# Tail of the fused DLRM tower kernel: output layer and store of the last two MLP chunks

A Trainium2 kernel in raw Bass, reviewed for correctness before it was run.

## The reference

~~~python
import numpy as np
import jax
import jax.numpy as jnp
def _softmax(x, axis=-1):
    return jax.nn.softmax(x, axis=axis)
def _gelu(x):
    return jax.nn.gelu(x, approximate=True)
def _silu(x):
    return jax.nn.silu(x)
def _sigmoid(x):
    return jax.nn.sigmoid(x)
def _layernorm(x, axis=-1, eps=1e-05):
    m = jnp.mean(x, axis=axis, keepdims=True)
    v = jnp.var(x, axis=axis, keepdims=True)
    return (x - m) / jnp.sqrt(v + eps)
def _scatter_add(tgt, idx, src, axis=0):
    return tgt.at[idx].add(src)
def _segment_sum(src, seg, n):
    return jax.ops.segment_sum(src, seg, n)
kernel_name = 'mk_dlrm_tower_d1_rec_r8_dcca1a'
def setup_inputs(seed: int=0):
    np.random.seed(seed)
    _w = jnp.asarray
    def _rec_inputs():
        import jax
        import jax.numpy as jnp
        _tk = jax.random.key(seed)
        dense_ctx = jax.random.normal(jax.random.fold_in(_tk, 190), (1024, 16), jnp.float32)
        ids = jnp.stack([jax.random.randint(jax.random.fold_in(_tk, 200 + f), (1024,), 0, v, jnp.int32) for f, v in enumerate([12500, 1250, 12500, 125000, 12500, 1250, 1250, 1000, 1000, 1250, 12500, 12500, 125000, 125000, 1250, 12500, 12500, 125000, 1250, 1000, 1000, 125000, 125000, 125000, 125000, 1000, 12500, 125000, 12500, 1250, 125000, 1000])], axis=1)
        tbl_0 = 0.05 * jax.random.normal(jax.random.fold_in(_tk, 500 + 0), (12500, 16), jnp.float32)
        tbl_1 = 0.05 * jax.random.normal(jax.random.fold_in(_tk, 500 + 1), (1250, 16), jnp.float32)
        tbl_2 = 0.05 * jax.random.normal(jax.random.fold_in(_tk, 500 + 2), (12500, 16), jnp.float32)
        tbl_3 = 0.05 * jax.random.normal(jax.random.fold_in(_tk, 500 + 3), (125000, 16), jnp.float32)
        tbl_4 = 0.05 * jax.random.normal(jax.random.fold_in(_tk, 500 + 4), (12500, 16), jnp.float32)
        tbl_5 = 0.05 * jax.random.normal(jax.random.fold_in(_tk, 500 + 5), (1250, 16), jnp.float32)
        tbl_6 = 0.05 * jax.random.normal(jax.random.fold_in(_tk, 500 + 6), (1250, 16), jnp.float32)
        tbl_7 = 0.05 * jax.random.normal(jax.random.fold_in(_tk, 500 + 7), (1000, 16), jnp.float32)
        tbl_8 = 0.05 * jax.random.normal(jax.random.fold_in(_tk, 500 + 8), (1000, 16), jnp.float32)
        tbl_9 = 0.05 * jax.random.normal(jax.random.fold_in(_tk, 500 + 9), (1250, 16), jnp.float32)
        tbl_10 = 0.05 * jax.random.normal(jax.random.fold_in(_tk, 500 + 10), (12500, 16), jnp.float32)
        tbl_11 = 0.05 * jax.random.normal(jax.random.fold_in(_tk, 500 + 11), (12500, 16), jnp.float32)
        tbl_12 = 0.05 * jax.random.normal(jax.random.fold_in(_tk, 500 + 12), (125000, 16), jnp.float32)
        tbl_13 = 0.05 * jax.random.normal(jax.random.fold_in(_tk, 500 + 13), (125000, 16), jnp.float32)
        tbl_14 = 0.05 * jax.random.normal(jax.random.fold_in(_tk, 500 + 14), (1250, 16), jnp.float32)
        tbl_15 = 0.05 * jax.random.normal(jax.random.fold_in(_tk, 500 + 15), (12500, 16), jnp.float32)
        tbl_16 = 0.05 * jax.random.normal(jax.random.fold_in(_tk, 500 + 16), (12500, 16), jnp.float32)
        tbl_17 = 0.05 * jax.random.normal(jax.random.fold_in(_tk, 500 + 17), (125000, 16), jnp.float32)
        tbl_18 = 0.05 * jax.random.normal(jax.random.fold_in(_tk, 500 + 18), (1250, 16), jnp.float32)
        tbl_19 = 0.05 * jax.random.normal(jax.random.fold_in(_tk, 500 + 19), (1000, 16), jnp.float32)
        tbl_20 = 0.05 * jax.random.normal(jax.random.fold_in(_tk, 500 + 20), (1000, 16), jnp.float32)
        tbl_21 = 0.05 * jax.random.normal(jax.random.fold_in(_tk, 500 + 21), (125000, 16), jnp.float32)
        tbl_22 = 0.05 * jax.random.normal(jax.random.fold_in(_tk, 500 + 22), (125000, 16), jnp.float32)
        tbl_23 = 0.05 * jax.random.normal(jax.random.fold_in(_tk, 500 + 23), (125000, 16), jnp.float32)
        tbl_24 = 0.05 * jax.random.normal(jax.random.fold_in(_tk, 500 + 24), (125000, 16), jnp.float32)
        tbl_25 = 0.05 * jax.random.normal(jax.random.fold_in(_tk, 500 + 25), (1000, 16), jnp.float32)
        tbl_26 = 0.05 * jax.random.normal(jax.random.fold_in(_tk, 500 + 26), (12500, 16), jnp.float32)
        tbl_27 = 0.05 * jax.random.normal(jax.random.fold_in(_tk, 500 + 27), (125000, 16), jnp.float32)
        tbl_28 = 0.05 * jax.random.normal(jax.random.fold_in(_tk, 500 + 28), (12500, 16), jnp.float32)
        tbl_29 = 0.05 * jax.random.normal(jax.random.fold_in(_tk, 500 + 29), (1250, 16), jnp.float32)
        tbl_30 = 0.05 * jax.random.normal(jax.random.fold_in(_tk, 500 + 30), (125000, 16), jnp.float32)
        tbl_31 = 0.05 * jax.random.normal(jax.random.fold_in(_tk, 500 + 31), (1000, 16), jnp.float32)
        _rk = jax.random.fold_in(_tk, 7)
        W_top1 = 0.0693375 * jax.random.normal(jax.random.fold_in(_tk, 801), (208, 512), jnp.float32)
        W_top2 = 0.0441942 * jax.random.normal(jax.random.fold_in(_tk, 802), (512, 256), jnp.float32)
        W_top3 = 0.0625 * jax.random.normal(jax.random.fold_in(_tk, 803), (256, 1), jnp.float32)
        b_top1 = jnp.zeros((512,), jnp.float32)
        b_top2 = jnp.zeros((256,), jnp.float32)
        return (dense_ctx, ids, tbl_0, tbl_1, tbl_2, tbl_3, tbl_4, tbl_5, tbl_6, tbl_7, tbl_8, tbl_9, tbl_10, tbl_11, tbl_12, tbl_13, tbl_14, tbl_15, tbl_16, tbl_17, tbl_18, tbl_19, tbl_20, tbl_21, tbl_22, tbl_23, tbl_24, tbl_25, tbl_26, tbl_27, tbl_28, tbl_29, tbl_30, tbl_31, W_top1, b_top1, W_top2, b_top2, W_top3)
    dense_ctx, ids, tbl_0, tbl_1, tbl_2, tbl_3, tbl_4, tbl_5, tbl_6, tbl_7, tbl_8, tbl_9, tbl_10, tbl_11, tbl_12, tbl_13, tbl_14, tbl_15, tbl_16, tbl_17, tbl_18, tbl_19, tbl_20, tbl_21, tbl_22, tbl_23, tbl_24, tbl_25, tbl_26, tbl_27, tbl_28, tbl_29, tbl_30, tbl_31, W_top1, b_top1, W_top2, b_top2, W_top3 = _rec_inputs()
    def _L0_rec_setup():
        import jax, jax.numpy as jnp
        import numpy as np
        B, M, D = (2048, 32, 16)
        LAYERS = [64, 64, 64]
        key = jax.random.key(seed)
        ks = jax.random.split(key, 4)
        inp = {'embeddings': jax.random.normal(ks[0], (B, M, D), dtype=jnp.float32)}
        hk_1 = M
        for i, hk in enumerate(LAYERS):
            scale = (2.0 / (M * hk_1 + hk)) ** 0.5
            inp[f'W{i}'] = jax.random.normal(ks[i + 1], (M, hk_1, hk), dtype=jnp.float32) * scale
            hk_1 = hk
        return inp
    _L0_rec_all = _L0_rec_setup()
    _L0_rec_in = {k: v for k, v in _L0_rec_all.items() if k in ('W0', 'W1', 'W2')}
    del _L0_rec_all
    return {'dense_ctx': dense_ctx, 'ids': ids, 'tbl_0': tbl_0, 'tbl_1': tbl_1, 'tbl_2': tbl_2, 'tbl_3': tbl_3, 'tbl_4': tbl_4, 'tbl_5': tbl_5, 'tbl_6': tbl_6, 'tbl_7': tbl_7, 'tbl_8': tbl_8, 'tbl_9': tbl_9, 'tbl_10': tbl_10, 'tbl_11': tbl_11, 'tbl_12': tbl_12, 'tbl_13': tbl_13, 'tbl_14': tbl_14, 'tbl_15': tbl_15, 'tbl_16': tbl_16, 'tbl_17': tbl_17, 'tbl_18': tbl_18, 'tbl_19': tbl_19, 'tbl_20': tbl_20, 'tbl_21': tbl_21, 'tbl_22': tbl_22, 'tbl_23': tbl_23, 'tbl_24': tbl_24, 'tbl_25': tbl_25, 'tbl_26': tbl_26, 'tbl_27': tbl_27, 'tbl_28': tbl_28, 'tbl_29': tbl_29, 'tbl_30': tbl_30, 'tbl_31': tbl_31, 'W_top1': W_top1, 'b_top1': b_top1, 'W_top2': W_top2, 'b_top2': b_top2, 'W_top3': W_top3, 'L0_rec_W0': _L0_rec_in['W0'], 'L0_rec_W1': _L0_rec_in['W1'], 'L0_rec_W2': _L0_rec_in['W2']}
def reference(dense_ctx, ids, tbl_0, tbl_1, tbl_2, tbl_3, tbl_4, tbl_5, tbl_6, tbl_7, tbl_8, tbl_9, tbl_10, tbl_11, tbl_12, tbl_13, tbl_14, tbl_15, tbl_16, tbl_17, tbl_18, tbl_19, tbl_20, tbl_21, tbl_22, tbl_23, tbl_24, tbl_25, tbl_26, tbl_27, tbl_28, tbl_29, tbl_30, tbl_31, W_top1, b_top1, W_top2, b_top2, W_top3, L0_rec_W0, L0_rec_W1, L0_rec_W2):
    import jax
    import jax.numpy as jnp
    def _L0_rec_ref(embeddings, W0, W1, W2):
        import jax, jax.numpy as jnp
        import numpy as np
        B, M, D = (2048, 32, 16)
        LAYERS = [64, 64, 64]
        x0 = embeddings
        xk = x0
        outs = []
        for W in (W0, W1, W2):
            xk = jax.nn.relu(jnp.einsum('bmd,bhd,mhk->bkd', x0, xk, W))
            outs.append(jnp.sum(xk, axis=2))
        return jnp.concatenate(outs, axis=1)
    e = jnp.stack([tbl_0[ids[:, 0]], tbl_1[ids[:, 1]], tbl_2[ids[:, 2]], tbl_3[ids[:, 3]], tbl_4[ids[:, 4]], tbl_5[ids[:, 5]], tbl_6[ids[:, 6]], tbl_7[ids[:, 7]], tbl_8[ids[:, 8]], tbl_9[ids[:, 9]], tbl_10[ids[:, 10]], tbl_11[ids[:, 11]], tbl_12[ids[:, 12]], tbl_13[ids[:, 13]], tbl_14[ids[:, 14]], tbl_15[ids[:, 15]], tbl_16[ids[:, 16]], tbl_17[ids[:, 17]], tbl_18[ids[:, 18]], tbl_19[ids[:, 19]], tbl_20[ids[:, 20]], tbl_21[ids[:, 21]], tbl_22[ids[:, 22]], tbl_23[ids[:, 23]], tbl_24[ids[:, 24]], tbl_25[ids[:, 25]], tbl_26[ids[:, 26]], tbl_27[ids[:, 27]], tbl_28[ids[:, 28]], tbl_29[ids[:, 29]], tbl_30[ids[:, 30]], tbl_31[ids[:, 31]]], axis=1)
    z = _L0_rec_ref(e, L0_rec_W0, L0_rec_W1, L0_rec_W2)
    z = z.reshape(z.shape[0], -1)
    h = jnp.concatenate([z, dense_ctx], axis=1)
    h = jnp.maximum(h @ W_top1 + b_top1, 0.0)
    h = jnp.maximum(h @ W_top2 + b_top2, 0.0)
    y = h @ W_top3
    return y
_drawn_inputs = setup_inputs
def setup_inputs(seed=0):
    import zlib
    import numpy as np
    out = dict(_drawn_inputs(seed))
    spreads = {'b_top1': (0.0, 2.0), 'b_top2': (0.0, 0.8)}
    factors = {'tbl_0': 8.0,
     'tbl_1': 8.0,
     'tbl_2': 8.0,
     'tbl_3': 8.0,
     'tbl_4': 8.0,
     'tbl_5': 8.0,
     'tbl_6': 8.0,
     'tbl_7': 8.0,
     'tbl_8': 8.0,
     'tbl_9': 8.0,
     'tbl_10': 8.0,
     'tbl_11': 8.0,
     'tbl_12': 8.0,
     'tbl_13': 8.0,
     'tbl_14': 8.0,
     'tbl_15': 8.0,
     'tbl_16': 8.0,
     'tbl_17': 8.0,
     'tbl_18': 8.0,
     'tbl_19': 8.0,
     'tbl_20': 8.0,
     'tbl_21': 8.0,
     'tbl_22': 8.0,
     'tbl_23': 8.0,
     'tbl_24': 8.0,
     'tbl_25': 8.0,
     'tbl_26': 8.0,
     'tbl_27': 8.0,
     'tbl_28': 8.0,
     'tbl_29': 8.0,
     'tbl_30': 8.0,
     'tbl_31': 8.0,
     'L0_rec_W0': 3.626,
     'L0_rec_W1': 8.0,
     'L0_rec_W2': 8.0,
     'dense_ctx': 7.609}
    for name, (base, spread) in spreads.items():
        noise = np.random.default_rng([zlib.crc32(name.encode()), seed]).standard_normal(out[name].shape)
        drawn = base * np.exp(spread * noise) if base else spread * noise
        out[name] = jnp.asarray(drawn.astype(out[name].dtype))
    for name, factor in factors.items():
        out[name] = (out[name] * factor).astype(out[name].dtype)
    return out
~~~

## The kernel before

This version passed the check below.

~~~python
from contextlib import ExitStack
from itertools import islice
import concourse.bass as bass
from concourse import mybir
F32 = mybir.dt.float32
I32 = mybir.dt.int32
ALU = mybir.AluOpType
ACT = mybir.ActivationFunctionType
AX_X = mybir.AxisListType.X
P = 128
BATCH = 1024
FIELDS = 32
DIM = 16
MAPS = 64
DENSE = 16
HID1, HID2 = 512, 256
ROWS = [12500, 1250, 12500, 125000, 12500, 1250, 1250, 1000, 1000, 1250, 12500, 12500, 125000, 125000, 1250,
        12500, 12500, 125000, 1250, 1000, 1000, 125000, 125000, 125000, 125000, 1000, 12500, 125000, 12500,
        1250, 125000, 1000]
COLS = BATCH * DIM
HALF = 512
PAIR = 2 * HALF
ROWS_OF = [32, 32] + [64] * 15
STEPS = len(ROWS_OF)
FIRST_ROW = [sum(ROWS_OF[:s]) for s in range(STEPS + 1)]
QUART = P // FIELDS
GATHERS_OF = [n // QUART for n in ROWS_OF]
GATHERS = max(GATHERS_OF)
TILES = FIELDS * MAPS // P
SHIFT = [13, 14, 15, 16] + list(range(1, 13))
LOW = 4
GROUP = 2
BLOCK = 2 * PAIR
X0_ROWS = FIELDS + max(SHIFT)
RING_COLUMNS = 24 * PAIR
RING = 4
POOL_RING = 4
POOL_OF = {0: (0, 0), 2: (2, 3), STEPS - 2: (5, 4), STEPS - 1: (5, 4)}
POOL_COUNT = [POOL_OF.get(s, (3, 3)) for s in range(STEPS)]
POOL_BEFORE = {0: [], 2: [3, 5], 3: [2, 3, 5], 4: [2, 3, 4, 5], 5: [2, 3, 4, 5, 5]}
GATHERED_FIRST = 34
GATHERS_AFTER = {1: [1, 1, 8], 2: [1, 1, 4]}
MORE_GATHERS = {(1, 1): [0, 0, 10], (1, 2): [0, 0, 4], (2, 1): [1, 11], (2, 2): [1, 1, 3]}
AHEAD = {0: (12, 16)}
def width(s):
    return DIM * ROWS_OF[s]
def half(s):
    return width(s) // 2
def pool_tiles(s, l):
    return list(range(TILES - POOL_COUNT[s][l - 1], TILES)) if l else []
def groups_of(s, l):
    tiles = list(range(TILES - POOL_COUNT[s][l - 1])) if l else list(range(LOW))
    return [tiles[i:i + GROUP] for i in range(0, len(tiles), GROUP)]
STAGES = [(0, 0)] + [x for s in range(STEPS) for x in ((s, 1), (s + 1, 0), (s, 2)) if x[0] < STEPS]
NUMBER = {x: n for n, x in enumerate(STAGES)}
def before(x):
    return sum(len(groups_of(*y)) for y in STAGES[:NUMBER[x]])
def after(x):
    return before(x) + len(groups_of(*x))
def pool_before(x):
    return sum(len(pool_tiles(*y)) for y in STAGES[:NUMBER[x]])
def pool_after(x):
    return pool_before(x) + len(pool_tiles(*x))
LAST = STEPS - 1
CHUNKS = [(0, 3)] + [(s, s + 2) for s in range(3, STEPS, 2)]
FINAL = len(CHUNKS) - 1
FIRST, SECOND, THIRD = range(3)
PIECES = {}
for c, (_, end) in enumerate(CHUNKS[:FINAL]):
    for piece in (FIRST, SECOND, THIRD):
        if end + piece < LAST:
            PIECES.setdefault(end + piece, []).append((c, piece))
PIECES[LAST] = [(FINAL - 1, SECOND), (FINAL - 1, THIRD)]
GROUP_OF = {(FINAL - 1, THIRD): 3}
ORDER = [x for s in range(STEPS) for x in PIECES.get(s, [])]
CHUNK_ROWS = [FIRST_ROW[end] - FIRST_ROW[a] for a, end in CHUNKS]
CHUNK_B = max(CHUNK_ROWS)
def runs(c):
    a, end = CHUNKS[c]
    cuts = [a] + [s for s in range(a + 1, end) if ROWS_OF[s] != ROWS_OF[s - 1]] + [end]
    return list(zip(cuts, cuts[1:]))
def inputs_after(c):
    return sum(2 * 3 * len(runs(i)) for i in range(c + 1))
H1_TILES, H2_TILES = HID1 // P, HID2 // P
TAKEN = [H1_TILES, H2_TILES, 1]
def made_after(c, piece):
    return ORDER.index((c, piece)) + 1
def taken_after(c, piece):
    return sum(TAKEN[x[1]] for x in ORDER[:made_after(c, piece)])
MADE, TAKEN_ALL = len(ORDER), sum(TAKEN[piece] for _, piece in ORDER)
def taken_before(s):
    return sum(TAKEN[piece] for i in range(s) for _, piece in PIECES.get(i, []))
def summed2_after(s):
    return FIRST_ROW[min(s + 1, LAST)] // 2 + (2 if s == LAST else 0)
def copies_after(s, l):
    return 4 * sum(1 for i in range(s + 1) if pool_tiles(i, l + 1))
def first_column(s, j):
    return TILES * DIM * FIRST_ROW[s] + width(s) * j
def tile_columns(s, j, count=1):
    at = first_column(s, j) % RING_COLUMNS
    return slice(at, at + width(s) * count)
def moved(s):
    return BLOCK // width(s) if s > 0 else GROUP
def landed(s, j):
    return 16 * sum(1 for i in range(s % 2, s + 1, 2) if TILES // moved(i) > j // moved(s))
def last_in_place(s, j):
    a = first_column(s, j) - RING_COLUMNS
    found = [(i, t) for i in range(s + 1) for t in range(TILES)
             if a < first_column(i, t) + width(i) and first_column(i, t) < a + width(s) * moved(s)]
    by_pool = [x for x in found if x[1] in pool_tiles(x[0], 2)]
    by_vector = [x for x in found if x not in by_pool]
    return by_vector[-1:], by_pool[-1:]
def rows_at(s):
    return X0_ROWS * DIM * FIRST_ROW[s]
def cin_tower_kernel(nc, table, ids, id_offset, dense_t, w0_a, w0_b, w0_sq, w1, w2,
                     wt1_a, wt1_b, bt1, wt2, bt2, wt3, x0_rows, out):
    with ExitStack() as ctx:
        def sb(name, shape, dt=F32):
            return ctx.enter_context(nc.sbuf_tensor(name, shape, dt))
        def psum(name, shape):
            return ctx.enter_context(nc.psum_tensor(name, shape, F32))
        def sem(name):
            return ctx.enter_context(nc.semaphore(name))
        ids_sb = sb("ids_sb", [P, BATCH // QUART], I32)
        off_sb = sb("off_sb", [P, 1], I32)
        row_sb = sb("row_sb", [P, BATCH // QUART], I32)
        emb = sb("emb", [P, 2, GATHERS * DIM])
        w0s_sb = sb("w0s_sb", [P, LOW, MAPS])
        wsq_sb = sb("wsq_sb", [P, MAPS])
        w1_sb = sb("w1_sb", [P, TILES, MAPS])
        w2_sb = sb("w2_sb", [P, TILES, MAPS])
        x0g = sb("x0g", [P, PAIR])
        x0bc = sb("x0bc", [P, RING_COLUMNS])
        prod = sb("prod", [P, RING, GROUP, PAIR])
        squares = sb("squares", [P, PAIR])
        pool_prod = sb("pool_prod", [P, POOL_RING, PAIR])
        x1_sb = sb("x1_sb", [P, PAIR])
        x2_sb = sb("x2_sb", [P, PAIR])
        relu = sb("relu", [P, 3, HALF])
        spare = sb("spare", [P, HALF])
        z = sb("z", [P, 3, BATCH // 2])
        zt_a = sb("zt_a", [P, CHUNK_B])
        zt_b = sb("zt_b", [MAPS + DENSE, BATCH])
        wt1a_sb = sb("wt1a_sb", [P, HID1])
        wt1b_sb = sb("wt1b_sb", [MAPS + DENSE, HID1])
        wt2_sb = sb("wt2_sb", [P, H1_TILES, HID2])
        h1 = sb("h1", [P, H1_TILES, CHUNK_B])
        h2 = sb("h2", [P, H2_TILES, CHUNK_B])
        y_sb = sb("y_sb", [1, CHUNK_B])
        wt3_sb = sb("wt3_sb", [P, HID2 // P])
        bt1_sb = sb("bt1_sb", [P, HID1 // P])
        bt2_sb = sb("bt2_sb", [P, HID2 // P])
        w0a_in = pool_prod[:, 0, 0:LOW * MAPS].rearrange("p (t k) -> p t k", k=MAPS)
        w0b_in = pool_prod[:, 1, 0:LOW * MAPS].rearrange("p (t k) -> p t k", k=MAPS)
        wsq_in = pool_prod[:, 2, 0:MAPS]
        y_ps = [psum(f"y{i}_ps", [P, HALF]) for i in range(2)]
        x1_ps = psum("x1_ps", [P, 2, HALF])
        x2_ps = psum("x2_ps", [P, 2, HALF])
        x0g_ps = psum("x0g_ps", [P, 2, HALF])
        hidden1_ps = [x0g_ps[:, 0, CHUNK_B * j:CHUNK_B * (j + 1)] for j in range(H1_TILES)]
        hidden2_ps = [x0g_ps[:, 1, CHUNK_B * j:CHUNK_B * (j + 1)] for j in range(H2_TILES)]
        output_ps = x0g_ps[0:1, 1, CHUNK_B * H2_TILES:CHUNK_B * (H2_TILES + 1)]
        final_ps = [x0g_ps[:, 0, :], x0g_ps[:, 1, :], x1_ps[:, 0, :], x1_ps[:, 1, :]]
        ids_in = sem("ids_in")
        weights_in = sem("weights_in")
        mlp_in = sem("mlp_in")
        wt2_in = sem("wt2_in")
        rows_done = sem("rows_done")
        gathered = [sem(f"gathered{i}") for i in range(2)]
        scratch_out = [sem(f"scratch_out{i}") for i in range(2)]
        x0g_in = sem("x0g_in")
        bc_in = [[sem(f"bc_in{i}_{g}") for g in range(TILES // GROUP)] for i in range(2)]
        w0_ready = sem("w0_ready")
        x0g_placed = sem("x0g_placed")
        squared = sem("squared")
        squares_used = sem("squares_used")
        products = sem("products")
        products_used = sem("products_used")
        pool_products = sem("pool_products")
        pool_products_used = sem("pool_products_used")
        spread_done = [sem(f"spread{l}_done") for l in range(2)]
        copied = [sem(f"copied{l}") for l in range(2)]
        relu_done = [sem(f"relu{l}_done") for l in range(3)]
        summed = [sem(f"summed{l}") for l in range(3)]
        act_summed1 = sem("act_summed1")
        zt_ready = sem("zt_ready")
        zt_last = sem("zt_last")
        mlp_mm = sem("mlp_mm")
        mlp_act = sem("mlp_act")
        last_act = sem("last_act")
        last_dve = sem("last_dve")
        stored = sem("stored")
        def y_bank(x):
            return y_ps[NUMBER[x] % 2]
        block = ctx.enter_context(nc.Block())
        @block.sync
        def _(sp):
            def store_rows(s):
                turn, c = s % 2, DIM * GATHERS_OF[s]
                sp.wait_ge(gathered[turn], 16 * sum(GATHERS_OF[turn:s + 1:2]))
                for a, b in ((0, FIELDS), (FIELDS, X0_ROWS)):
                    rows = bass.AP(x0_rows.tensor, rows_at(s) + a * width(s), [[c, QUART * (b - a)], [1, c]])
                    sp.dma_start(rows, emb[0:QUART * (b - a), turn, 0:c]).then_inc(scratch_out[turn], 16)
            def load_x0g(s):
                sp.wait_ge(scratch_out[s % 2], 32 * (s // 2 + 1))
                if s > 0:
                    sp.wait_ge(x0g_placed, s)
                    sp.wait_ge(squared, s)
                rows = bass.AP(x0_rows.tensor, rows_at(s),
                               [[width(s), FIELDS], [QUART * width(s), QUART], [1, width(s)]])
                sp.dma_start(x0g[:, 0:width(s)], rows).then_inc(x0g_in, 16)
            def wait_free(s, j):
                by_vector, by_pool = last_in_place(s, j)
                for i, t in by_vector:
                    sp.wait_ge(products, before((i, 2)) + t // GROUP + 1)
                for i, t in by_pool:
                    sp.wait_ge(pool_products, pool_before((i, 2)) + pool_tiles(i, 2).index(t) + 1)
            def load_weights(s):
                for dst, src in {2: ((wt1a_sb[:], wt1_a), (zt_b[MAPS:, :], dense_t)),
                                 3: ((wt1b_sb[:], wt1_b), (wt3_sb[:], wt3), (bt1_sb[:], bt1), (bt2_sb[:], bt2))
                                 }.get(s, ()):
                    sp.dma_start(dst, src).then_inc(mlp_in, 16)
                if s == 4:
                    sp.dma_start(wt2_sb[:], wt2).then_inc(wt2_in, 16)
            def load_tiles(s):
                store_at, load_at = AHEAD.get(s, (TILES, TILES))
                for j in range(0, TILES + 1, moved(s)):
                    if s + 1 < STEPS:
                        if j == store_at:
                            store_rows(s + 1)
                        if j == load_at:
                            load_x0g(s + 1)
                    if j == TILES:
                        break
                    if j == TILES // 2:
                        load_weights(s)
                    wait_free(s, j)
                    rows = bass.AP(x0_rows.tensor, rows_at(s) + SHIFT[j] * width(s),
                                   [[width(s), FIELDS], [0, QUART], [1, width(s) * moved(s)]])
                    sp.dma_start(x0bc[:, tile_columns(s, j, moved(s))], rows
                                 ).then_inc(bc_in[s % 2][j // moved(s)], 16)
            sp.dma_start(ids_sb[:], ids).then_inc(ids_in, 16)
            sp.dma_start(off_sb[:], id_offset).then_inc(ids_in, 16)
            for dst, src in ((w0a_in, w0_a), (w0b_in, w0_b), (wsq_in, w0_sq), (w1_sb[:], w1), (w2_sb[:], w2)):
                sp.dma_start(dst, src).then_inc(weights_in, 16)
            store_rows(0)
            load_x0g(0)
            for s in range(STEPS):
                load_tiles(s)
            sp.wait_ge(stored, 16 * len(CHUNKS))
        @block.gpsimd
        def _(pool):
            all_gathers = iter([(s, n) for s in range(STEPS) for n in range(GATHERS_OF[s])])
            def gather(count):
                for s, n in islice(all_gathers, count):
                    turn, at = s % 2, FIRST_ROW[s] // QUART + n
                    if n == 0 and s >= 2:
                        pool.wait_ge(scratch_out[turn], 32 * (s // 2))
                    pool.indirect_dma_start(emb[:, turn, DIM * n:DIM * (n + 1)], None, table,
                                            bass.IndirectOffsetOnAxis(row_sb[:, at:at + 1], 0)
                                            ).then_inc(gathered[turn], 16)
            def layer(s, l, x):
                if not pool_tiles(s, l):
                    return
                gathers = MORE_GATHERS.get((s, l), GATHERS_AFTER[l])
                pool.wait_ge(copied[l - 1], copies_after(s, l - 1))
                for k, j in enumerate(pool_tiles(s, l)):
                    pool.wait_ge(bc_in[s % 2][j // moved(s)], landed(s, j))
                    n = pool_before((s, l)) + k
                    if n >= POOL_RING:
                        pool.wait_ge(pool_products_used, n - POOL_RING + 1)
                    pool.tensor_tensor(pool_prod[:, n % POOL_RING, 0:width(s)], x0bc[:, tile_columns(s, j)],
                                       x[:, 0:width(s)], ALU.mult).then_inc(pool_products, 1)
                    if k < len(gathers):
                        gather(gathers[k])
            pool.wait_ge(rows_done, 1)
            gather(GATHERS_OF[0])
            pool.wait_ge(rows_done, 2)
            gather(GATHERED_FIRST - GATHERS_OF[0])
            pool.wait_ge(w0_ready, 2)
            for s in range(STEPS):
                layer(s, 1, x1_sb)
                layer(s, 2, x2_sb)
        @block.vector
        def _(dve):
            def product(s, n, group, x, h=None):
                if n >= RING and h != 1:
                    dve.wait_ge(products_used, n - RING + 1)
                count = len(group)
                halves = slice(0, 2) if h is None else slice(h, h + 1)
                tiles = x0bc[:, tile_columns(s, group[0], count)].rearrange("p (t c) -> p t c", t=count)
                out, left = (t.rearrange("p t (h c) -> p t h c", h=2)[:, :, halves, :]
                             for t in (prod[:, n % RING, 0:count, 0:width(s)], tiles))
                right = x[:, halves, 0:half(s)].unsqueeze(1).to_broadcast(list(left.shape))
                made = dve.tensor_tensor(out, left, right, ALU.mult)
                if h != 0:
                    made.then_inc(products, 1)
            def layer0(s):
                dve.wait_ge(x0g_placed, s + 1)
                for g, group in enumerate(groups_of(s, 0)):
                    dve.wait_ge(bc_in[s % 2][group[0] // moved(s)], landed(s, group[0]))
                    product(s, before((s, 0)) + g, group, x0g_ps)
            def layer(s, l, x):
                for g, group in enumerate(groups_of(s, l)):
                    if l == 1:
                        dve.wait_ge(bc_in[s % 2][group[0] // moved(s)], landed(s, group[0]))
                    n = before((s, l)) + g
                    if g == 0:
                        for h in range(2):
                            dve.wait_ge(spread_done[l - 1], 4 * s + 2 * h + 2)
                            product(s, n, group, x, h)
                    else:
                        product(s, n, group, x)
            def sums(s, l):
                dve.wait_ge(relu_done[l], s + 1)
                dve.tensor_reduce(z[:, l, FIRST_ROW[s] // 2:FIRST_ROW[s + 1] // 2],
                                  relu[:, l, 0:half(s)].rearrange("p (b d) -> p b d", d=DIM), AX_X,
                                  ALU.add).then_inc(summed[l], 1)
            def last_sums():
                rows = ROWS_OF[LAST] // 4
                for part in range(2):
                    dve.wait_ge(relu_done[2], summed2_after(LAST) - 1 + part)
                    at = FIRST_ROW[LAST] // 2 + rows * part
                    dve.tensor_reduce(z[:, 2, at:at + rows],
                                      relu[:, 2, DIM * rows * part:DIM * rows * (part + 1)].rearrange(
                                          "p (b d) -> p b d", d=DIM), AX_X, ALU.add).then_inc(summed[2], 1)
            def last_hidden(h, j, bias, signal, ps):
                dve.wait_ge(mlp_mm, signal)
                dve.tensor_scalar(h[:, j, 0:CHUNK_ROWS[FINAL]], ps, bias, 0.0, ALU.add, ALU.max).then_inc(last_dve, 1)
            def last_chunk():
                n = CHUNK_ROWS[FINAL]
                for j in range(1, H1_TILES, 2):
                    last_hidden(h1, j, bt1_sb[:, j:j + 1], MADE + j + 1, final_ps[j][:, 0:n])
                last_hidden(h2, 1, bt2_sb[:, 1:2], MADE + H1_TILES + 2, final_ps[1][:, 0:n])
            def last_input():
                dve.wait_ge(summed[2], 2)
                for h in range(2):
                    rows = ROWS_OF[LAST] // 2
                    at = FIRST_ROW[LAST] + rows * h
                    dve.tensor_copy(zt_b[0:MAPS, at:at + rows],
                                    z[MAPS * h:MAPS * (h + 1), 2, FIRST_ROW[LAST] // 2:]).then_inc(zt_last, 1)
            dve.wait_ge(ids_in, 32)
            for cols in (slice(0, GATHERS_OF[0]), slice(GATHERS_OF[0], BATCH // QUART)):
                dve.tensor_tensor(row_sb[:, cols], ids_sb[:, cols],
                                  off_sb[:].to_broadcast([P, cols.stop - cols.start]), ALU.add).then_inc(rows_done, 1)
            dve.wait_ge(weights_in, 16 * 5)
            dve.tensor_tensor(w0s_sb[:], w0a_in, w0b_in, ALU.add).then_inc(w0_ready, 1)
            dve.tensor_scalar(wsq_sb[:], wsq_in, 1.0 / QUART, None, ALU.mult).then_inc(w0_ready, 1)
            layer0(0)
            for s in range(STEPS):
                layer(s, 1, x1_ps)
                if s < LAST:
                    layer0(s + 1)
                sums(s, 0)
                layer(s, 2, x2_ps)
            sums(LAST, 1)
            last_sums()
            last_input()
            last_chunk()
        @block.scalar
        def _(act):
            def place_x0g(s):
                act.wait_ge(x0g_in, 16 * (s + 1))
                if s > 0:
                    act.wait_ge(products, after((s - 1, 0)))
                taken = taken_before(s - 1)
                if taken > 0:
                    act.wait_ge(mlp_act, taken)
                act.activation(x0g_ps[:, :, 0:half(s)], x0g[:, 0:width(s)].rearrange("p (h c) -> p h c", h=2),
                               ACT.Copy).then_inc(x0g_placed, 1)
            def square(s):
                if s > 0:
                    act.wait_ge(squares_used, s)
                act.activation(squares[:, 0:width(s)], x0g[:, 0:width(s)], ACT.Square).then_inc(squared, 1)
            def finish(s, l, x=None, x_sb=None):
                ps = y_bank((s, l))
                act.wait_ge(products_used, after((s, l)))
                if x is not None:
                    for h in range(2):
                        for copy in range(2):
                            act.activation(x[MAPS * copy:MAPS * (copy + 1), h, 0:half(s)],
                                           ps[MAPS * h:MAPS * (h + 1), 0:half(s)], ACT.Relu
                                           ).then_inc(spread_done[l], 1)
                if l == 2 and s < LAST:
                    for b in range(ROWS_OF[s] // 2):
                        cols, at = slice(DIM * b, DIM * (b + 1)), FIRST_ROW[s] // 2 + b
                        act.activation(relu[:, l, cols], ps[:, cols], ACT.Relu,
                                       accum_out=z[:, l, at:at + 1]).then_inc(relu_done[l], 1)
                    return
                if s > 0 and l == 0:
                    act.wait_ge(summed[0], s)
                if s > 0 and l == 1:
                    act.wait_ge(act_summed1, s)
                if l == 2:
                    for part in range(2):
                        cols = slice(half(s) // 2 * part, half(s) // 2 * (part + 1))
                        act.activation(relu[:, l, cols], ps[:, cols], ACT.Relu).then_inc(relu_done[l], 1)
                    return
                act.activation(relu[:, l, 0:half(s)], ps[:, 0:half(s)], ACT.Relu).then_inc(relu_done[l], 1)
                if x is not None and pool_tiles(s, l + 1):
                    act.wait_ge(relu_done[l], s + 1)
                    for h in range(2):
                        for copy in range(2):
                            act.activation(x_sb[MAPS * copy:MAPS * (copy + 1), half(s) * h:half(s) * (h + 1)],
                                           relu[MAPS * h:MAPS * (h + 1), l, 0:half(s)], ACT.Copy
                                           ).then_inc(copied[l], 1)
            def sums1(s):
                act.wait_ge(relu_done[1], s + 1)
                for b in range(ROWS_OF[s] // 2):
                    cols, at = slice(DIM * b, DIM * (b + 1)), FIRST_ROW[s] // 2 + b
                    made = act.activation(spare[:, cols], relu[:, 1, cols], ACT.Copy, accum_out=z[:, 1, at:at + 1])
                made.then_inc(act_summed1, 1)
            def mlp_input(c, layers):
                first = FIRST_ROW[CHUNKS[c][0]]
                for l in layers:
                    if l == 2:
                        act.wait_ge(relu_done[2], summed2_after(min(CHUNKS[c][1], LAST) - 1))
                    elif l == 1:
                        act.wait_ge(act_summed1, min(CHUNKS[c][1], LAST))
                        if c == FINAL:
                            act.wait_ge(summed[1], 1)
                    else:
                        act.wait_ge(summed[l], CHUNKS[c][1])
                    for a, end in runs(c):
                        if l == 2:
                            end = min(end, LAST)
                        rows = slice(FIRST_ROW[a], FIRST_ROW[end])
                        dst = zt_b[0:MAPS, rows] if l == 2 else (
                            zt_a[MAPS * l:MAPS * (l + 1), rows.start - first:rows.stop - first])
                        dst = dst.rearrange("p (s h b) -> p s h b", s=end - a, h=2)
                        for h in range(2):
                            src = z[MAPS * h:MAPS * (h + 1), l, rows.start // 2:rows.stop // 2]
                            act.activation(dst[:, :, h, :], src.rearrange("p (s b) -> p s b", s=end - a),
                                           ACT.Copy).then_inc(zt_ready, 1)
            def hidden1(c, j, signal, ps):
                act.wait_ge(mlp_mm, signal)
                act.activation(h1[:, j, 0:CHUNK_ROWS[c]], ps, ACT.Relu, bias=bt1_sb[:, j:j + 1]).then_inc(mlp_act, 1)
            def hidden2(c, j, signal, ps):
                act.wait_ge(mlp_mm, signal)
                act.activation(h2[:, j, 0:CHUNK_ROWS[c]], ps, ACT.Relu, bias=bt2_sb[:, j:j + 1]).then_inc(mlp_act, 1)
            def output(c, signal, taken, ps):
                n, first = CHUNK_ROWS[c], FIRST_ROW[CHUNKS[c][0]]
                act.wait_ge(mlp_mm, signal)
                if c > 0:
                    act.wait_ge(stored, 16 * c)
                act.activation(y_sb[:, 0:n], ps, ACT.Copy).then_inc(mlp_act, 1)
                act.wait_ge(mlp_act, taken)
                act.dma_start(out[first:first + n, :].rearrange("b o -> o b"), y_sb[:, 0:n]).then_inc(stored, 16)
            def take(c, piece):
                n, signal = CHUNK_ROWS[c], made_after(c, piece)
                if piece == FIRST:
                    for j in range(H1_TILES):
                        hidden1(c, j, signal, hidden1_ps[j][:, 0:n])
                elif piece == SECOND:
                    for j in range(H2_TILES):
                        hidden2(c, j, signal, hidden2_ps[j][:, 0:n])
                else:
                    output(c, signal, taken_after(c, piece), output_ps[:, 0:n])
            def last_chunk():
                n = CHUNK_ROWS[FINAL]
                for j in range(0, H1_TILES, 2):
                    act.wait_ge(mlp_mm, MADE + j + 1)
                    act.activation(h1[:, j, 0:n], final_ps[j][:, 0:n], ACT.Relu, bias=bt1_sb[:, j:j + 1]
                                   ).then_inc(last_act, 1)
                act.wait_ge(mlp_mm, MADE + H1_TILES + 1)
                act.activation(h2[:, 0, 0:n], final_ps[0][:, 0:n], ACT.Relu, bias=bt2_sb[:, 0:1]).then_inc(last_act, 1)
                output(FINAL, MADE + H1_TILES + H2_TILES + 1, TAKEN_ALL + 1, final_ps[2][0:1, 0:n])
            place_x0g(0)
            square(0)
            finish(0, 0, x1_ps, x1_sb)
            for s in range(STEPS):
                if s < LAST:
                    place_x0g(s + 1)
                    square(s + 1)
                for c, piece in PIECES.get(s, []):
                    if piece == FIRST:
                        mlp_input(c, range(3))
                finish(s, 1, x2_ps, x2_sb)
                if s < LAST:
                    finish(s + 1, 0, x1_ps, x1_sb)
                for c, piece in PIECES.get(s, []):
                    take(c, piece)
                if s < LAST:
                    sums1(s)
                else:
                    mlp_input(FINAL, (2, 0, 1))
                finish(s, 2)
            last_chunk()
        @block.tensor
        def _(pe):
            def contract(s, ps, w, moving, first, final):
                for h in range(2):
                    made = pe.matmul(ps[MAPS * h:MAPS * (h + 1), 0:half(s)], w,
                                     moving[:, half(s) * h:half(s) * (h + 1)], start=first, stop=final)
                return made
            def wait_bank(x):
                n = NUMBER[x]
                if n >= 2:
                    s, l = STAGES[n - 2]
                    pe.wait_ge(relu_done[l], summed2_after(s) if l == 2 else s + 1)
            def layer0(s):
                wait_bank((s, 0))
                ps = y_bank((s, 0))
                pe.wait_ge(squared, s + 1)
                contract(s, ps, wsq_sb[:], squares[:], True, False).then_inc(squares_used, 1)
                groups = groups_of(s, 0)
                for g, group in enumerate(groups):
                    n = before((s, 0)) + g
                    pe.wait_ge(products, n + 1)
                    for i, t in enumerate(group):
                        made = contract(s, ps, w0s_sb[:, t, :], prod[:, n % RING, i, :], False, t == LOW - 1)
                    made.then_inc(products_used, 1)
            def layer(s, l, w, between={}):
                wait_bank((s, l))
                ps = y_bank((s, l))
                groups, tiles = groups_of(s, l), pool_tiles(s, l)
                for g, group in enumerate(groups):
                    for c, piece in between.get(g, []):
                        mlp(c, piece)
                    for k, t in enumerate(tiles):
                        if POOL_BEFORE[len(tiles)][k] == g:
                            n = pool_before((s, l)) + k
                            pe.wait_ge(pool_products, n + 1)
                            contract(s, ps, w[:, t, :], pool_prod[:, n % POOL_RING, :], False,
                                     False).then_inc(pool_products_used, 1)
                    n = before((s, l)) + g
                    pe.wait_ge(products, n + 1)
                    last = g == len(groups) - 1
                    for i, t in enumerate(group):
                        made = contract(s, ps, w[:, t, :], prod[:, n % RING, i, :], g == i == 0,
                                        last and i == len(group) - 1)
                    made.then_inc(products_used, 1)
            def mlp(c, piece):
                n, first = CHUNK_ROWS[c], FIRST_ROW[CHUNKS[c][0]]
                if piece == FIRST:
                    pe.wait_ge(zt_ready, inputs_after(c))
                    if c == 0:
                        pe.wait_ge(mlp_in, 16 * 6)
                    else:
                        pe.wait_ge(mlp_act, taken_after(c - 1, FIRST))
                    for j in range(H1_TILES):
                        out_f = slice(P * j, P * (j + 1))
                        pe.matmul(hidden1_ps[j][:, 0:n], wt1a_sb[:, out_f], zt_a[:, 0:n], start=True, stop=False)
                        made = pe.matmul(hidden1_ps[j][:, 0:n], wt1b_sb[:, out_f], zt_b[:, first:first + n], start=False,
                                         stop=True)
                elif piece == SECOND:
                    pe.wait_ge(mlp_act, max(taken_after(c, FIRST), taken_after(c - 1, THIRD) if c > 0 else 0))
                    if c == 0:
                        pe.wait_ge(wt2_in, 16)
                    for j in range(H2_TILES):
                        for k in range(H1_TILES):
                            made = pe.matmul(hidden2_ps[j][:, 0:n], wt2_sb[:, k, P * j:P * (j + 1)], h1[:, k, 0:n],
                                             start=k == 0, stop=k == H1_TILES - 1)
                else:
                    pe.wait_ge(mlp_act, taken_after(c, SECOND))
                    for k in range(H2_TILES):
                        made = pe.matmul(output_ps[:, 0:n], wt3_sb[:, k:k + 1], h2[:, k, 0:n], start=k == 0,
                                         stop=k == H2_TILES - 1)
                made.then_inc(mlp_mm, 1)
            def last_chunk():
                n, b = CHUNK_ROWS[FINAL], slice(BATCH - CHUNK_ROWS[FINAL], BATCH)
                pe.wait_ge(zt_ready, inputs_after(FINAL))
                pe.wait_ge(mlp_act, TAKEN_ALL)
                for j in range(H1_TILES):
                    pe.matmul(final_ps[j][:, 0:n], wt1a_sb[:, P * j:P * (j + 1)], zt_a[:, 0:n], start=True, stop=False)
                pe.wait_ge(zt_last, 2)
                for j in range(H1_TILES):
                    pe.matmul(final_ps[j][:, 0:n], wt1b_sb[:, P * j:P * (j + 1)], zt_b[:, b], start=False,
                              stop=True).then_inc(mlp_mm, 1)
                for k in range(H1_TILES):
                    if k % 2 == 0:
                        pe.wait_ge(last_act, k // 2 + 1)
                    else:
                        pe.wait_ge(last_dve, k // 2 + 1)
                    for j in range(H2_TILES):
                        if k == 0:
                            pe.wait_ge(last_dve if j else last_act, 1)
                        made = pe.matmul(final_ps[j][:, 0:n], wt2_sb[:, k, P * j:P * (j + 1)], h1[:, k, 0:n],
                                         start=k == 0, stop=k == H1_TILES - 1)
                        if k == H1_TILES - 1:
                            made.then_inc(mlp_mm, 1)
                pe.wait_ge(last_act, H1_TILES // 2 + 1)
                pe.wait_ge(last_dve, H1_TILES // 2 + 1)
                for k in range(H2_TILES):
                    made = pe.matmul(final_ps[2][0:1, 0:n], wt3_sb[:, k:k + 1], h2[:, k, 0:n], start=k == 0,
                                     stop=k == H2_TILES - 1)
                made.then_inc(mlp_mm, 1)
            pe.wait_ge(weights_in, 16 * 5)
            pe.wait_ge(w0_ready, 2)
            layer0(0)
            for s in range(STEPS):
                layer(s, 1, w1_sb)
                if s < LAST:
                    layer0(s + 1)
                between = {}
                for c, piece in PIECES.get(s, []):
                    if (c, piece) in GROUP_OF:
                        between.setdefault(GROUP_OF[c, piece], []).append((c, piece))
                    else:
                        mlp(c, piece)
                layer(s, 2, w2_sb, between)
            last_chunk()
def kernel(**inputs):
    import numpy as np
    import concourse.bacc as bacc
    from concourse.bass_utils import run_bass_kernel_spmd
    get = {k: np.asarray(v) for k, v in inputs.items()}
    w0 = get["L0_rec_W0"]
    p = np.arange(P)[:, None]
    left = (p // QUART + np.array(SHIFT)[None, :]) % FIELDS
    maps = np.broadcast_to(p % MAPS, left.shape)
    right = np.broadcast_to((p // QUART + QUART * (p % QUART)) % FIELDS, left.shape)
    low, other = left[:, :LOW], right[:, :LOW]
    twice = (low - other) % FIELDS == FIELDS // 2
    offsets = np.concatenate([[0], np.cumsum(ROWS)[:-1]]).astype(np.int32)
    arrays = {
        "table": np.concatenate([get[f"tbl_{f}"] for f in range(FIELDS)], axis=0),
        "ids": np.concatenate([get["ids"].T[:, FIRST_ROW[s]:FIRST_ROW[s + 1]].reshape(P, -1) for s in range(STEPS)],
                              axis=1),
        "id_offset": np.repeat(offsets, QUART)[:, None],
        "dense_t": get["dense_ctx"].T,
        "w0_a": w0[low, other],
        "w0_b": np.where(twice[:, :, None], np.zeros_like(w0[0, 0]), w0[other, low]),
        "w0_sq": w0[right[:, 0], right[:, 0]],
        "w1": get["L0_rec_W1"][left, maps],
        "w2": get["L0_rec_W2"][left, maps],
        "wt1_a": get["W_top1"][0:P],
        "wt1_b": get["W_top1"][P:],
        "bt1": get["b_top1"].reshape(HID1 // P, P).T,
        "wt2": get["W_top2"].reshape(HID1 // P, P, HID2).transpose(1, 0, 2),
        "bt2": get["b_top2"].reshape(HID2 // P, P).T,
        "wt3": get["W_top3"].reshape(HID2 // P, P).T,
    }
    arrays = {k: np.ascontiguousarray(a) for k, a in arrays.items()}
    nc = bacc.Bacc("TRN2", target_bir_lowering=False, num_devices=1)
    args = [nc.dram_tensor(k, a.shape, mybir.dt.from_np(a.dtype), kind="ExternalInput").ap()
            for k, a in arrays.items()]
    x0_rows = nc.dram_tensor("x0_rows", [X0_ROWS * COLS], F32, kind="Internal").ap()
    out = nc.dram_tensor("out", [BATCH, 1], F32, kind="ExternalOutput").ap()
    cin_tower_kernel(nc, *args, x0_rows, out)
    r = run_bass_kernel_spmd(nc, [arrays], core_ids=[0])
    return r.results[0]["out"]
~~~

## The change

The change takes the output piece of the second-to-last chunk out of the middle of the last CIN layer and runs it in the tail, where the tensor engine would otherwise wait for the final chunk's second hidden layer. A separate `h2_last` buffer keeps the earlier chunk's `h2` alive until then. The two output rows sit side by side in one PSUM bank and in a doubled `y_sb`, so the last 256 results leave in one DMA instead of two.

~~~diff
--- before.py
+++ after.py
@@ -69,10 +69,9 @@
 for c, (_, end) in enumerate(CHUNKS[:FINAL]):
     for piece in (FIRST, SECOND, THIRD):
         if end + piece < LAST:
             PIECES.setdefault(end + piece, []).append((c, piece))
-PIECES[LAST] = [(FINAL - 1, SECOND), (FINAL - 1, THIRD)]
-GROUP_OF = {(FINAL - 1, THIRD): 3}
+PIECES[LAST] = [(FINAL - 1, SECOND)]
 ORDER = [x for s in range(STEPS) for x in PIECES.get(s, [])]
 CHUNK_ROWS = [FIRST_ROW[end] - FIRST_ROW[a] for a, end in CHUNKS]
 CHUNK_B = max(CHUNK_ROWS)
 def runs(c):
@@ -145,9 +144,10 @@
         wt1b_sb = sb("wt1b_sb", [MAPS + DENSE, HID1])
         wt2_sb = sb("wt2_sb", [P, H1_TILES, HID2])
         h1 = sb("h1", [P, H1_TILES, CHUNK_B])
         h2 = sb("h2", [P, H2_TILES, CHUNK_B])
-        y_sb = sb("y_sb", [1, CHUNK_B])
+        h2_last = sb("h2_last", [P, H2_TILES, CHUNK_B])
+        y_sb = sb("y_sb", [1, 2 * CHUNK_B])
         wt3_sb = sb("wt3_sb", [P, HID2 // P])
         bt1_sb = sb("bt1_sb", [P, HID1 // P])
         bt2_sb = sb("bt2_sb", [P, HID2 // P])
         w0a_in = pool_prod[:, 0, 0:LOW * MAPS].rearrange("p (t k) -> p t k", k=MAPS)
@@ -246,9 +246,9 @@
             store_rows(0)
             load_x0g(0)
             for s in range(STEPS):
                 load_tiles(s)
-            sp.wait_ge(stored, 16 * len(CHUNKS))
+            sp.wait_ge(stored, 16 * FINAL)
         @block.gpsimd
         def _(pool):
             all_gathers = iter([(s, n) for s in range(STEPS) for n in range(GATHERS_OF[s])])
             def gather(count):
@@ -330,9 +330,9 @@
             def last_chunk():
                 n = CHUNK_ROWS[FINAL]
                 for j in range(1, H1_TILES, 2):
                     last_hidden(h1, j, bt1_sb[:, j:j + 1], MADE + j + 1, final_ps[j][:, 0:n])
-                last_hidden(h2, 1, bt2_sb[:, 1:2], MADE + H1_TILES + 2, final_ps[1][:, 0:n])
+                last_hidden(h2_last, 1, bt2_sb[:, 1:2], MADE + H1_TILES + 2, final_ps[1][:, 0:n])
             def last_input():
                 dve.wait_ge(summed[2], 2)
                 for h in range(2):
                     rows = ROWS_OF[LAST] // 2
@@ -462,10 +462,18 @@
                     act.wait_ge(mlp_mm, MADE + j + 1)
                     act.activation(h1[:, j, 0:n], final_ps[j][:, 0:n], ACT.Relu, bias=bt1_sb[:, j:j + 1]
                                    ).then_inc(last_act, 1)
                 act.wait_ge(mlp_mm, MADE + H1_TILES + 1)
-                act.activation(h2[:, 0, 0:n], final_ps[0][:, 0:n], ACT.Relu, bias=bt2_sb[:, 0:1]).then_inc(last_act, 1)
-                output(FINAL, MADE + H1_TILES + H2_TILES + 1, TAKEN_ALL + 1, final_ps[2][0:1, 0:n])
+                act.activation(h2_last[:, 0, 0:n], final_ps[0][:, 0:n], ACT.Relu, bias=bt2_sb[:, 0:1]
+                               ).then_inc(last_act, 1)
+                act.wait_ge(stored, 16 * (FINAL - 1))
+                at = CHUNK_ROWS[FINAL - 1]
+                for i, cols in enumerate((slice(0, at), slice(at, at + n))):
+                    act.wait_ge(mlp_mm, MADE + H1_TILES + H2_TILES + i + 1)
+                    act.activation(y_sb[:, cols], final_ps[2][0:1, cols], ACT.Copy).then_inc(mlp_act, 1)
+                act.wait_ge(mlp_act, TAKEN_ALL + 2)
+                act.dma_start(out[BATCH - at - n:BATCH, :].rearrange("b o -> o b"), y_sb[:, 0:at + n]
+                              ).then_inc(stored, 16)
             place_x0g(0)
             square(0)
             finish(0, 0, x1_ps, x1_sb)
             for s in range(STEPS):
@@ -509,15 +517,13 @@
                     pe.wait_ge(products, n + 1)
                     for i, t in enumerate(group):
                         made = contract(s, ps, w0s_sb[:, t, :], prod[:, n % RING, i, :], False, t == LOW - 1)
                     made.then_inc(products_used, 1)
-            def layer(s, l, w, between={}):
+            def layer(s, l, w):
                 wait_bank((s, l))
                 ps = y_bank((s, l))
                 groups, tiles = groups_of(s, l), pool_tiles(s, l)
                 for g, group in enumerate(groups):
-                    for c, piece in between.get(g, []):
-                        mlp(c, piece)
                     for k, t in enumerate(tiles):
                         if POOL_BEFORE[len(tiles)][k] == g:
                             n = pool_before((s, l)) + k
                             pe.wait_ge(pool_products, n + 1)
@@ -578,12 +584,17 @@
                         made = pe.matmul(final_ps[j][:, 0:n], wt2_sb[:, k, P * j:P * (j + 1)], h1[:, k, 0:n],
                                          start=k == 0, stop=k == H1_TILES - 1)
                         if k == H1_TILES - 1:
                             made.then_inc(mlp_mm, 1)
+                at = CHUNK_ROWS[FINAL - 1]
+                for k in range(H2_TILES):
+                    made = pe.matmul(final_ps[2][0:1, 0:at], wt3_sb[:, k:k + 1], h2[:, k, 0:at], start=k == 0,
+                                     stop=k == H2_TILES - 1)
+                made.then_inc(mlp_mm, 1)
                 pe.wait_ge(last_act, H1_TILES // 2 + 1)
                 pe.wait_ge(last_dve, H1_TILES // 2 + 1)
                 for k in range(H2_TILES):
-                    made = pe.matmul(final_ps[2][0:1, 0:n], wt3_sb[:, k:k + 1], h2[:, k, 0:n], start=k == 0,
+                    made = pe.matmul(final_ps[2][0:1, at:at + n], wt3_sb[:, k:k + 1], h2_last[:, k, 0:n], start=k == 0,
                                      stop=k == H2_TILES - 1)
                 made.then_inc(mlp_mm, 1)
             pe.wait_ge(weights_in, 16 * 5)
             pe.wait_ge(w0_ready, 2)
@@ -591,15 +602,11 @@
             for s in range(STEPS):
                 layer(s, 1, w1_sb)
                 if s < LAST:
                     layer0(s + 1)
-                between = {}
                 for c, piece in PIECES.get(s, []):
-                    if (c, piece) in GROUP_OF:
-                        between.setdefault(GROUP_OF[c, piece], []).append((c, piece))
-                    else:
-                        mlp(c, piece)
-                layer(s, 2, w2_sb, between)
+                    mlp(c, piece)
+                layer(s, 2, w2_sb)
             last_chunk()
 def kernel(**inputs):
     import numpy as np
     import concourse.bacc as bacc
~~~

## The check

The check is the build for the chip, then a run in the instruction-level simulator with its race detector on. The run must end, and the outputs must be finite and agree with the reference within bounds. The ways it can end:

A. it passes
B. a data race: two accesses to the same memory (SBUF, PSUM or DRAM) that nothing orders, a PSUM bank conflict among them
C. a semaphore race: a wait that different increments can meet, or an increment or clear that is not ordered with a wait and can change what the wait sees
D. deadlock or hang: instructions wait on each other for ever, whether the build finds the cycle, the simulator stops, or the run times out
E. NaN or inf turns up in an output or on the way
F. wrong values: finite, but they differ from the reference by more than the check allows
G. a read of memory that was never written or still holds another tile's data, or an access out of bounds
H. the build refuses the kernel: no space, an operand or instruction that the hardware rules do not allow, or a check of the builder such as low-precision accumulation
I. the chip stops the program with an error

## The review, before the run

**Constants.** `CHUNKS` has 8 entries of 128 rows each, so `FINAL` is 7. `PIECES[16]` is now only `(6, SECOND)`. `MADE` is 6·3 + 1 + 1 = 20 and `TAKEN_ALL` is 6·7 + 4 + 2 = 48.

**`mlp_mm`.** The pieces bring it to 20, the final hidden1 tiles to 24 and the hidden2 tiles to 26. Chunk 6's output makes it 27 and the final output 28. ACT waits for `MADE + H1_TILES + H2_TILES + i + 1`, which is 27 and 28. DVE waits for 26 before it writes `h2_last`. These counts agree.

**`mlp_act`.** PE waits for 48 at the start of its `last_chunk`, which covers `hidden2` of chunk 6. The two tail copies bring it to 50, matching `act.wait_ge(mlp_act, TAKEN_ALL + 2)`.

**`stored`.** Chunks 0 to 5 give 96, and ACT waits for `16 * (FINAL - 1)` = 96 before it overwrites `y_sb`. The joint store gives 112, and SP waits for `16 * FINAL` = 112. There is no deadlock or ambiguous wait.

**`h2` and `h2_last`.** Chunk 6's `h2` is complete once `mlp_act` is 48, and nothing overwrites it afterwards. `h2_last` is written by ACT and DVE and read after `last_act` 3 and `last_dve` 3. Safe.

**`h1`.** The final chunk overwrites it only after `mlp_mm` 21, which follows chunk 6's SECOND in PE order. Safe.

**`y_sb` and `out`.** Columns 0:256 go to rows 768:1024. Chunk 6 starts at `FIRST_ROW[13]` = 768, so the layout is right.

**Space.** SBUF grows by 1.5 KiB to about 205 KiB per partition, under the roughly 208 KiB available. PSUM stays at eight banks.

**First write into `final_ps[2]`.** This bank, `x1_ps[:, 0, :]`, held hidden1 tile 2. ACT's read of it raises `last_act` to 2, and PE waits for that before the k = 2 matmuls. Chunk 6's output matmul is therefore ordered after the read.

**The two output rows in `final_ps[2]`.** This place deserves the least trust. PE writes `final_ps[2][0:1, 0:at]` and raises `mlp_mm` to 27. ACT may then run its first copy, `act.activation(y_sb[:, cols], final_ps[2][0:1, cols], ACT.Copy)`, on columns 0:128.

PE's next write is `final_ps[2][0:1, at:at + n]`: columns 128:256, same bank, same partition. The waits before it are `pe.wait_ge(last_act, H1_TILES // 2 + 1)` and the matching `last_dve` wait. `last_act` 3 comes from the `h2_last` activation, which ACT issues before that copy. PE never waits for `mlp_act` 49, and ACT's first copy waits only for 27.

Neither access is ordered after the other. They are also likely to coincide: finishing `h2_last[:, 0]` lets ACT go on to the copy and is one of the events that release PE.

The byte ranges are disjoint, but the Trainium skill's "PSUM — Partial Sum Buffer" says a TensorE write and a ScalarE read in one bank and quadrant collide whichever columns they touch.

The earlier code avoids this pairing. The four `final_ps` tiles lie in four banks. Within `hidden1_ps` and within `hidden2_ps`, whose tiles share a bank, one `mlp_mm` increment follows all the writes. The old tail wrote this bank's output once and read it afterwards.

**Accumulation flags.** The second group's `start` clears written-bits over the first group's columns, but that group has finished and its data stays. The sums would be right apart from the collision.

**Numerics.** The same matmuls run on the same operands in the same order of k.

The remaining doubt is whether the detector works by bank or only by bytes.

A 0.14, B 0.79, C 0.01, D 0.01, E 0.01, F 0.01, G 0.01, H 0.01, I 0.01

Forecast: B

## The result

The version failed with a data race.

~~~text
PsumBankConflict: PSUM bank conflict (core 0): Activation READ(x1_ps) and the earlier PE WRITE(x1_ps) both use PSUM bank 2, partitions 0-31, and nothing orders them: the earlier instruction is PE instruction #1402 and engine Activation is only synchronized with PE instructions through #1400. Two engines may not access one 2048-byte PSUM bank within the same 32-partition quadrant at the same time, reads included and whether or not their bytes overlap (here partitions 0-0 on PE and 0-0 on Activation): the bank is one single-ported RAM per partition and the hardware does not arbitrate. On trn2 the NEFF runs to completion and NRT reports TRAINIUM_NC_ERROR_TYPE_PSUM_COLLISION (NRT_EXEC_COMPLETED_WITH_ERR, code 1004), a colliding read can return corrupted data and a colliding Activation or DVE write is mostly dropped; measured for every pairing of a PE write, an Activation read or write and a DVE read or write in one block, clean across quadrants and across banks. Order the two with a semaphore wait, or put them on different banks. (neuron-cc's scheduler fences such pairs, in a pass concourse does not run; Tile serializes the accesses to each PSUM bank.)
Prior Instruction I-6003 :  PE Matmult out=[dt.float32@x1_ps_set+128:[[1024, 1], [1, 128]]] in=[dt.float32@h2_last_set+128:[[256, 128], [1, 128]], dt.float32@wt3_sb_set+1:[[2, 128], [1, 1]]] start_tensor_calc=False stop_tensor_calc=True tile_size=(128, 32) tile_position=(0, 0)  update:S[mlp_mm]++1
Current Instruction I-4117 : ACT Activation wait:S[mlp_mm]>=27 out=[dt.float32@y_sb_set:[[256, 1], [1, 128]]] in=[dt.float32@x1_ps_set:[[1024, 1], [1, 128]], 0, 1, 0] func=ActivationFunctionType.Copy  update:S[mlp_act]++1
~~~

## The repair

A later version passed the same check. Against the failing version:

~~~diff
--- before.py
+++ after.py
@@ -467,9 +467,9 @@
                                ).then_inc(last_act, 1)
                 act.wait_ge(stored, 16 * (FINAL - 1))
                 at = CHUNK_ROWS[FINAL - 1]
-                for i, cols in enumerate((slice(0, at), slice(at, at + n))):
+                for i, (a, count) in enumerate(((0, at), (at, n))):
                     act.wait_ge(mlp_mm, MADE + H1_TILES + H2_TILES + i + 1)
-                    act.activation(y_sb[:, cols], final_ps[2][0:1, cols], ACT.Copy).then_inc(mlp_act, 1)
+                    act.activation(y_sb[:, a:a + count], final_ps[3 - i][0:1, 0:count], ACT.Copy).then_inc(mlp_act, 1)
                 act.wait_ge(mlp_act, TAKEN_ALL + 2)
                 act.dma_start(out[BATCH - at - n:BATCH, :].rearrange("b o -> o b"), y_sb[:, 0:at + n]
                               ).then_inc(stored, 16)
@@ -587,13 +587,13 @@
                             made.then_inc(mlp_mm, 1)
                 at = CHUNK_ROWS[FINAL - 1]
                 for k in range(H2_TILES):
-                    made = pe.matmul(final_ps[2][0:1, 0:at], wt3_sb[:, k:k + 1], h2[:, k, 0:at], start=k == 0,
+                    made = pe.matmul(final_ps[3][0:1, 0:at], wt3_sb[:, k:k + 1], h2[:, k, 0:at], start=k == 0,
                                      stop=k == H2_TILES - 1)
                 made.then_inc(mlp_mm, 1)
                 pe.wait_ge(last_act, H1_TILES // 2 + 1)
                 pe.wait_ge(last_dve, H1_TILES // 2 + 1)
                 for k in range(H2_TILES):
-                    made = pe.matmul(final_ps[2][0:1, at:at + n], wt3_sb[:, k:k + 1], h2_last[:, k, 0:n], start=k == 0,
+                    made = pe.matmul(final_ps[2][0:1, 0:n], wt3_sb[:, k:k + 1], h2_last[:, k, 0:n], start=k == 0,
                                      stop=k == H2_TILES - 1)
                 made.then_inc(mlp_mm, 1)
             pe.wait_ge(weights_in, 16 * 5)
~~~

## Which parts matter

Each of these was run through the same check:

- only the part of the repair at lines 470 to 472 (from `for i, cols in enumerate((slice(0, at), slice(at, at + n))):`) of the failing version: gave wrong values ("output 0 (1024, 1): relative error 3.730e-01 (under 2e-2 is asked for); farthest at (887, 0): -13.974068641662598 for 29.647775650024414")
- only the part of the repair at lines 590 to 590 (from `made = pe.matmul(final_ps[2][0:1, 0:at], wt3_sb[:, k:k + 1], h2[:, k, `) of the failing version: failed with a data race, as before
- the repair without its part at lines 590 to 590 (from `made = pe.matmul(final_ps[2][0:1, 0:at], wt3_sb[:, k:k + 1], h2[:, k, `) of the failing version: gave wrong values ("output 0 (1024, 1): relative error 3.185e-01 (under 2e-2 is asked for); farthest at (887, 0): -13.974068641662598 for 29.647775650024414")
- the repair without its part at lines 596 to 596 (from `made = pe.matmul(final_ps[2][0:1, at:at + n], wt3_sb[:, k:k + 1], h2_l`) of the failing version: gave wrong values ("output 0 (1024, 1): relative error 5.762e-01 (under 2e-2 is asked for); farthest at (934, 0): 63.25426483154297 for 8.010431289672852")

## Why

**The fault.** The change gives the tail two output groups in one PSUM bank, with a signal to ACT between them. `final_ps[2]` is `x1_ps[:, 0, :]`, which the tool calls bank 2.

PE first writes chunk 6's row into `final_ps[2][0:1, 0:at]` and raises `mlp_mm` to 27. It then writes the final chunk's row into `final_ps[2][0:1, at:at + n]` and raises `mlp_mm` to 28. With `MADE` = 20, ACT's first copy waits for 20 + 4 + 2 + 0 + 1 = 27. It reads columns 0:128 of that bank.

The wait for 27 orders ACT after chunk 6's two output matmuls and after nothing later. The message says the same: ACT is "only synchronized with PE instructions through #1400". The conflicting write is "PE instruction #1402". Its operands (`h2_last_set+128`, `wt3_sb_set+1`, `x1_ps_set+128`) identify it as the k = 1 matmul of the final output.

The other direction is open too. Before its second group PE waits for `last_act` 3 and `last_dve` 3. ACT raises `last_act` to 3 with the `h2_last` activation, which precedes the copy in its program. PE never waits for the copy's `mlp_act` increment. The columns are disjoint, but the rule goes by bank and quadrant, and both accesses are on partition 0.

**The repair.** Chunk 6's row moves to `final_ps[3]`, which is `x1_ps[:, 1, :]`, another bank. ACT's first copy reads it there through `final_ps[3 - i]`. PE's last write and ACT's first read now touch different banks, so no ordering is needed. ACT's second copy reads `final_ps[2]` only after `mlp_mm` reaches 28, and PE writes nothing there after that.

The new use of `final_ps[3]` is itself ordered. DVE's read of hidden1 tile 3 raises `last_dve` to 2, and PE waits for that at k = 3, before the output matmuls. This is a cure, not a silenced check.

**The parts.**
- Line 590 alone still races. ACT still reads `final_ps[2]` at 27 while PE writes its columns 128:256.
- The ACT lines alone stop the race report, since the first copy leaves the bank PE is writing. The values are wrong: the first copy finds hidden1 tile 3's leftover row in `final_ps[3]`, and the second finds chunk 6's row in columns 0:128.
- Without line 590, rows 768 to 895 still get that leftover. Row 887 shows the same -13.974068641662598 in both runs.
- Without line 596, the final row sits in columns 128:256 while ACT reads 0:128, which still hold hidden1 tile 2's row. The farthest row, 934, lies in the last chunk.

So the bank ACT reads first decides the race. Line 590 puts the right data in that bank, and line 596 only matches PE's columns to ACT's. The `h2_last` buffer, the doubled `y_sb` and the `stored` counts are left alone by the repair.

A smaller alternative is to have both copies wait for 28, which gives up the overlap (not run).

**Not settled.** The k = 0 matmul of the same group is just as unordered by the code, but the tool names only k = 1. The repair without its ACT lines was not run. No run shows the failing version's own output values.

## On a chip

It would do harm on a chip whenever the two accesses coincide. The Trainium skill's "PSUM — Partial Sum Buffer" reports, as measured on trn2, that a TensorE write and a ScalarE read in one bank and quadrant raise `PSUM_COLLISION` (status 1004) even on disjoint columns, and that the colliding read mostly returns wrong data, here chunk 6's results. How often the two would meet in time in this kernel is not shown.

## The review in hindsight

The review was right. The deciding step was to ask of the shared bank what each side waits for: "PE never waits for `mlp_act` 49, and ACT's first copy waits only for 27." It then judged the pair by bank and quadrant and did not stop at the disjoint columns.

It also traced where `last_act` 3 comes from. That ruled out the PE wait which looks as if it might cover the copy.

The review tells the story with ACT's copy first and PE's write after it. The simulator met the pair the other way round, with PE's write as the earlier instruction. Since the review claimed that neither order is enforced, this is no flaw.

Its remaining doubt, whether the detector goes by bank or by bytes, is settled by the message: "reads included and whether or not their bytes overlap".

## What to carry to other kernels

When a change packs two results into one PSUM bank, check the second write against the read of the first, because disjoint columns do not separate them. A semaphore raised between two groups in one bank can let the reader start while the writer is still at work there. Ways out are to signal once after the last write, to make the second write wait for the first read, or to put each separately signalled result in its own bank. With any of them, check the bank's earlier readers and its next writer as well. When a result moves to another bank, move writer and reader together: moving only the reader here ended the race report and gave wrong values.
